# A change to a kernel

A Trainium2 kernel in raw Bass. Each change is traced through the code before it is run; then its result is given, and at the end why.

## The inputs

From the reference program:

~~~python
kernel_name = 'mk_hybrid_d1_jaxref_r8_fd46b3'
~~~

The reference program's inputs, by name, type and shape:

~~~text
L0_attn_a_X: float32 [1, 2048, 128]
L0_attn_a_Wq: float32 [4, 128, 128]
L0_attn_a_Wk: float32 [4, 128, 128]
L0_attn_a_Wv: float32 [4, 128, 128]
L0_attn_a_Wg: float32 [4, 128, 128]
L0_attn_a_Wo: float32 [4, 128, 128]
L0_attn_a_W1: float32 [4, 128, 256]
L0_attn_a_W2: float32 [4, 256, 128]
L0_attn_a_ln_scale: float32 [128]
L0_attn_a_ln_bias: float32 [128]
L0_attn_a_gn_scale: float32 [4, 128]
L0_attn_a_gn_bias: float32 [4, 128]
L0_attn_b_conv_w: float32 [128, 1, 4]
L0_attn_b_conv_b: float32 [128]
L0_attn_b_qk_w: float32 [256, 128]
L0_attn_b_v_w: float32 [256, 128]
L0_attn_b_g_w: float32 [256, 128]
L0_attn_b_g_b: float32 [256]
L0_attn_b_o_w: float32 [128, 256]
L0_attn_b_ln_g: float32 [128]
L0_attn_b_ln_b: float32 [128]
L0_attn_b_freqs: float32 [16, 16]
L0_attn_b_gamma: float32 [16, 1, 1]
L0_ffn_gate_w: float32 [8, 128]
L0_ffn_shared_gate: float32 [256, 128]
L0_ffn_shared_up: float32 [256, 128]
L0_ffn_shared_down: float32 [128, 256]
L0_ffn_r_gate: float32 [8, 256, 128]
L0_ffn_r_up: float32 [8, 256, 128]
L0_ffn_r_down: float32 [8, 128, 256]
~~~

## The kernel

This version passes the check below. Parts that the changes do not touch are left out, as marked.

~~~python
from contextlib import ExitStack
import numpy as np
import concourse.bass as bass
from concourse import mybir
ALU = mybir.AluOpType
ACT = mybir.ActivationFunctionType
AX = mybir.AxisListType
F32 = mybir.dt.float32
I32 = mybir.dt.int32
P = 128
T = 2048
NCH = T // P
D = 128
LAYERS, HEADS, DH, FA = 4, 8, 16, 256
QUARTER = HEADS // 2
GROUPS = NCH // 2
STEPS = LAYERS * GROUPS
EPS = 1e-5
RING = 4
# ... lines 20 to 30 left out
    earlier = (np.arange(P)[:, None] < np.arange(P)[None, :]).astype(np.float32)
# ... lines 32 to 62 left out
def wait(eng, sem, value):
    if isinstance(value, int) and value <= 0:
        return
    eng.wait_ge(sem, value)
# ... lines 67 to 70 left out
def build(nc, a, outs):
    ctx = ExitStack()
    with ctx:
# ... lines 74 to 84 left out
        banks = ctx.enter_context(nc.psum_tensor("banks", [P, 8, 512], F32))
        at = 3 * P + QUARTER + NCH
        route = {}
        for name, n in (("earlier", P), ("ones", P), ("rev", EXPERTS), ("tile_no", TILES),
                        ("restart", EXPERTS * NCH)):
            route[name] = small[:, at:at + n]
            at += n
        ffn_w = {
            "gate": sb("gate_sb", [P, EXPERTS]),
# ... lines 94 to 108 left out
        ow = {"qk": sb("qk_sb", [P, 256]), "v": sb("v_sb", [P, 2, P]), "g": sb("g_sb", [P, 2, P]),
# ... lines 110 to 150 left out
def retention(nc, a, xin, resid, out_stats, consts, small, banks, loaded_x, loaded_small, ffn_w, rows_in,
# ... lines 152 to 154 left out
    with ctx:
# ... lines 156 to 160 left out
        wo = sb("wo", [P, LAYERS, D])
# ... lines 162 to 182 left out
        qk = sb("qk", [P, RING, 2, 2, D])
        qkT = sb("qkT", [P, RING, 2, 2, P])
        qexp = sb("qexp", [P, 2, 2, QUARTER, P])
        ve = sb("ve", [P, RING, 2, 4, 2, 2, DH])
        th = sb("th", [P, RING, 2 * P])
        gate = sb("gate", [P, GROUPS, 2 * P])
        att = sb("att", [P, 2, HEADS, P])
        state = sb("state", [P, 2, D])
        kvm = sb("kvm", [P, 2, D])
        yT = sb("yT", [P, 2, P])
        yc = sb("yc", [P, RING, 2, D])
        sq = sb("sq", [P, 2, D])
        ynT = sb("ynT", [P, 2 * P])
        gyT = sb("gyT", [P, 2, P])
        hT = sb("hT", [P, 2, 2 * P])
        vmean = sb("vmean", [P, LAYERS, HEADS])
        zero_rows = sb("zero_rows", [P, TILES, ROW])
        b_qk, b_vg = banks[:, 0, :], banks[:, 1, :]
        b_att = banks[:, 2:4, :].rearrange("p b (h n) -> p (b h) n", n=P)
        b_y, b_sum, b_xz, b_t = banks[:, 4, :], banks[:, 5, :], banks[:, 6, :], banks[:, 7, :]
        s = {n: sem(n) for n in (
            "loaded_early_x", "loaded_early_rot", "loaded_first", "loaded_w", "loaded_ids", "zeroed", "halved",
            "start_chain", "start_rs", "resid_init",
            "qk_ready", "vg_ready", "qkt_ready", "att_ready", "kv_ready", "y_ready", "ytok_ready",
            "gyt_ready", "wo_ready", "xzt_ready", "w1_ready", "w2_ready",
            "v_mean", "v_centred",
            "qkT_sb", "qexp_act", "att_raw", "yT_sb", "yc_sb", "sq_ready", "ynT_sb", "xzT_sb", "v_sb",
            "hT_sb",
            "rot_sum", "att_masked_rest",
            "rot_ready", "gate_ready", "att_masked", "kv_taken", "state_ready",
            "var_ready", "bn_stats_done", "bn_aggr_done", "rs_chain", "rs_ready", "xz_ready",
            "yn_ready", "gy_ready", "yr_ready", "x_next", "joined")}
        EARLY = 4
        N_FIRST, N_W = 6, 12
        HALF = HEADS // 2
        def pair(t, g):
            p2 = (g & (GROUPS - 1)) * 2
            return t[:, bass.ds(p2, 2), :]
        def layer(g):
            return (g >> 3) & (LAYERS - 1)
        LAG = 7
        def run(step):
            def go(eng):
                for t in range(STEPS + LAG):
                    step(t, t % RING, lambda n: 0 <= t - n < STEPS)
            return go
        with nc.Block() as blk:
            @blk.sync
            def _(sp):
                x_by_chunk = a["X"].rearrange("b (c p) d -> p (b c) d", p=P)
                sp.dma_start(xin[:, 0:EARLY], x_by_chunk[:, 0:EARLY]).then_inc(s["loaded_early_x"], 16)
                sp.dma_start(small[:], a["small"]).then_inc(loaded_small, 16)
                for n, name in enumerate(("Wq", "Wk", "Wv", "Wg")):
                    sp.dma_start(wqkvg[:, 0, n, :], a[name][0]).then_inc(s["loaded_first"], 16)
                for at in range(EARLY, NCH, 4):
                    sp.dma_start(rot[:, :, at:at + 4], a["rot"][:, :, at:at + 4]).then_inc(s["loaded_w"], 16)
                for n, name in enumerate(("Wq", "Wk", "Wv", "Wg")):
                    sp.dma_start(wqkvg[:, 1:, n, :], a[name][1:].rearrange("l c d -> c l d")) \
                      .then_inc(s["loaded_w"], 16)
                sp.dma_start(wo[:], a["Wo"].rearrange("l c d -> c l d")).then_inc(s["loaded_w"], 16)
                sp.dma_start(w1[:], a["W1"].rearrange("l c f -> c l f")).then_inc(s["loaded_w"], 16)
                sp.dma_start(w2[:], a["W2"].rearrange("l (f c) d -> c l f d", c=P)).then_inc(s["loaded_w"], 16)
                sp.dma_start(ffn_w["gate"][:], a["gateT"]).then_inc(loaded_ffn, 16)
                sp.dma_start(ffn_w["s_gu"][:], a["s_gu"]).then_inc(loaded_ffn, 16)
                sp.dma_start(ffn_w["s_down"][:], a["s_down"]).then_inc(loaded_ffn, 16)
                sp.dma_start(ffn_w["routed"][:], a["routed"]).then_inc(loaded_ffn, 16)
                sp.dma_start(token_ids[:], a["token_ids"]).then_inc(s["loaded_ids"], 16)
                sp.wait_ge(s["zeroed"], 4)
                for rows in rows_in:
                    sp.dma_start(rows.rearrange("(j p) d -> p j d", p=P), zero_rows[:]) \
                      .then_inc(loaded_ffn, 16)
            @blk.scalar
            def _(act):
                act.dma_start(lnsb[:, 0:1], a["ln_scale"].rearrange("(c o) -> c o", o=1)) \
                   .then_inc(s["loaded_first"], 16)
                act.dma_start(lnsb[:, 1:2], a["ln_bias"].rearrange("(c o) -> c o", o=1)) \
                   .then_inc(s["loaded_first"], 16)
                act.dma_start(xin[:, EARLY:], a["X"].rearrange("b (c p) d -> p (b c) d", p=P)[:, EARLY:]) \
                   .then_inc(loaded_x, 16)
                act.dma_start(rot[:, :, 0:EARLY], a["rot"][:, :, 0:EARLY]).then_inc(s["loaded_early_rot"], 16)
                for n, name in enumerate(("gn_scale", "gn_bias")):
                    act.dma_start(gn[:, n], a[name]).then_inc(s["loaded_w"], 16)
                act.wait_ge(s["loaded_first"], 16 * N_FIRST)
                def raw_scores(g, c):
                    wait(act, s["y_ready"], 2 * g + c - 1)
                    wait(act, s["att_ready"], 2 * g + c + 1)
                    act.activation(att[:, c, HALF:HEADS], b_att[:, HALF:HEADS], ACT.Copy) \
                       .then_inc(s["att_raw"], 1)
                def step(t, u, on):
                    if on(4):
                        g, v = t - 4, (u - 4) % RING
                        wait(act, s["gyt_ready"], g - 3)
                        wait(act, s["ytok_ready"], g + 1)
                        act.activation(yc[:, v].rearrange("p a b -> p (a b)"), b_y[:, 0:256], ACT.Copy) \
                           .then_inc(s["yc_sb"], 1)
# ... lines 278 to 283 stand in the diff
                        wait(act, s["gyt_ready"], g + 1)
                        wait(act, s["gy_ready"], g)
                        act.activation(ynT[:], b_xz[:, 0:256], ACT.Identity,
                                       scale=gn[:, 0, layer(g):layer(g) + 1],
# ... lines 288 to 299 stand in the diff
                        wait(act, s["att_ready"], 2 * g - 2)
                        for hd in range(QUARTER):
                            ins = act.activation(qexp[:, v % 2, :, hd, :], qkT[:, v, 0], ACT.Copy,
                                                 scale=headmask[:, hd:hd + 1])
                        ins.then_inc(s["qexp_act"], 1)
                    lo, hi = (0 if on(0) else 2), (4 if on(6) else 2)
                    if hi > lo:
                        wait(act, s["xzt_ready"], t + 1)
                        if on(7):
                            wait(act, s["w1_ready"], t - 6)
                        if on(1):
                            wait(act, s["qk_ready"], t)
                        act.activation(xzT[:, lo:hi].rearrange("p a b -> p (a b)"),
                                       b_xz[:, lo * P:hi * P], ACT.Identity,
                                       scale=lnsb[:, 0:1], bias=lnsb[:, 1:2]).then_inc(s["xzT_sb"], 1)
                    if on(3):
                        g = t - 3
                        wait(act, s["y_ready"], 2 * g + 2)
                        wait(act, s["ytok_ready"], g)
                        act.activation(yT[:].rearrange("p a b -> p (a b)"), b_y[:, 0:256], ACT.Copy) \
                           .then_inc(s["yT_sb"], 1)
                    if on(0):
                        g, v = t, u
                        wait(act, s["vg_ready"], g + 1)
                        wait(act, s["y_ready"], 2 * g - 6)
                        wait(act, s["gate_ready"], g - 3)
                        for c in range(2):
                            src = b_vg[:, c * P:c * P + P].rearrange("p (q j d) -> p q j d", q=4, j=2)
                            dst = ve[:, v, c].rearrange("p q e j d -> p q (e j) d")[:, :, 0:4:3, :]
                            act.activation(dst, src, ACT.Copy)
                        act.activation(th[:, v], b_vg[:, 256:512], ACT.Tanh, scale=0.5).then_inc(s["v_sb"], 1)
                    if on(2):
                        raw_scores(t - 2, 0)
                    if on(6):
                        g = t - 6
                        wait(act, s["w1_ready"], g + 1)
                        wait(act, s["w2_ready"], g)
                        act.activation(hT[:].rearrange("p a b -> p (a b)"), b_t, ACT.Gelu_apprx_tanh) \
                           .then_inc(s["hT_sb"], 1)
                run(step)(act)
            @blk.gpsimd
            def _(pool):
                pool.memset(ve[:], 0.0).then_inc(s["zeroed"], 1)
                pool.memset(state[:], 0.0).then_inc(s["zeroed"], 1)
                pool.memset(zero_rows[:, :, 0:D], 0.0).then_inc(s["zeroed"], 1)
                pool.wait_ge(loaded_small, 16)
                def masked(g, c):
                    wait(pool, s["att_raw"], 2 * g + c + 1)
                    pool.tensor_tensor(att[:, c, HALF:HEADS], att[:, c, HALF:HEADS],
                                       spread(causal.unsqueeze(1), 1, HALF), ALU.mult) \
                        .then_inc(s["att_masked_rest"], 1)
                def step(t, u, on):
                    if t == 4:
                        pool.wait_ge(s["loaded_ids"], 16)
                        pool.tensor_copy(zero_rows[:, :, D:ROW].bitcast(I32),
                                         token_ids[:, NCH:].unsqueeze(2)) \
                            .then_inc(s["zeroed"], 1)
                    if on(3):
                        masked(t - 3, 1)
                    if isinstance(t, int) and t == 2:
                        pool.wait_ge(s["loaded_w"], 16 * N_W)
                        pool.tensor_scalar(gn[:], gn[:], 0.5, None, ALU.mult).then_inc(s["halved"], 1)
                    if on(1):
                        g, v = t - 1, (u - 1) % RING
                        wait(pool, s["rot_ready"], g + 1)
                        wait(pool, s["kv_ready"], g - 3)
                        wait(pool, s["qkt_ready"], g - 3)
                        pool.tensor_tensor(qk[:, v].rearrange("p a b c -> p (a b c)"),
                                           cosq[:].rearrange("p a b -> p (a b)"),
                                           sinq[:].rearrange("p a b -> p (a b)"), ALU.add) \
                            .then_inc(s["rot_sum"], 1)
                    if on(2):
                        masked(t - 2, 0)
                run(step)(pool)
            @blk.tensor
            def _(pe):
                pe.wait_ge(s["loaded_first"], 16 * N_FIRST)
                pe.wait_ge(loaded_small, 16)
                pe.wait_ge(s["zeroed"], 2)
                def scores(g, v, c):
                    wait(pe, s["qexp_act"], g + 1)
                    wait(pe, s["att_raw"], 2 * g + c)
                    wait(pe, s["att_masked"], 2 * g + c)
                    for hh in range(2):
                        rows = slice(64 * hh, 64 * hh + 64)
                        ins = pe.matmul(b_att[:, 4 * hh:4 * hh + 4, :], qkT[rows, v, 1, c],
                                        qexp[rows, v % 2, c], start=True, stop=True)
                    ins.then_inc(s["att_ready"], 1)
                def outputs(g, v, c):
                    wait(pe, s["state_ready"], 2 * g + c)
                    if c == 0:
                        wait(pe, s["yc_sb"], g)
                    wait(pe, s["att_masked_rest"], 2 * g + c + 1)
                    wait(pe, s["att_masked"], 2 * g + c + 1)
                    out = b_y[:, c * P:c * P + P]
                    pe.matmul(out, state[:, c], qkT[:, v, 0, c], start=True, stop=False,
                              skip_group_check=True)
                    for e in range(2):
                        for q in range(4):
                            ins = pe.matmul(out[32 * q:32 * q + 32, :],
                                            ve[:, v, c, q, e].rearrange("p j d -> p (j d)"),
                                            att[:, c, 2 * q + e, :], start=False, stop=(e == 1),
                                            skip_group_check=True)
# ... lines 403 to 409 stand in the diff
                        wait(pe, s["xzT_sb"], t)
                        wait(pe, s["yn_ready"], g + 1)
# ... lines 412 to 444 stand in the diff
                            wait(pe, s["ynT_sb"], t - 4)
                        wait(pe, s["xz_ready"], t + 1)
                        for n in range(lo, hi):
                            ins = pe.transpose(b_xz[:, n * P:n * P + P], xz[:, n], eye)
                        ins.then_inc(s["xzt_ready"], 1)
                    if on(3):
                        outputs(t - 3, w, 1)
                    if on(2):
                        scores(t - 2, (u - 2) % RING, 0)
                    if on(0):
                        wait(pe, s["xzT_sb"], t + 1)
                        wait(pe, s["v_centred"], 2 if t >= GROUPS // 2 else 1)
                        wait(pe, s["gate_ready"], t)
                        for c in range(2):
                            pe.matmul(b_vg[:, c * P:c * P + P], xzT[:, c], wqkvg[:, layer(t), 2, :],
                                      start=True, stop=True)
                        pe.matmul(b_vg[:, 256:512], wqkvg[:, layer(t), 3, :], xzT[:, 0:2],
                                  start=True, stop=True).then_inc(s["vg_ready"], 1)
                    if on(3):
                        wait(pe, s["yT_sb"], t - 2)
                        for c in range(2):
# ... lines 466 to 472 stand in the diff
                                            w1[:, layer(t - 6), f * P:f * P + P], xzT[:, 2:4],
                                            start=True, stop=True)
                        ins.then_inc(s["w1_ready"], 1)
                    if on(0):
                        wait(pe, s["rot_ready"], t)
                        for c in range(2):
# ... lines 479 to 499 stand in the diff
                        for n in range(4):
                            ins = pe.transpose(b_t[:, n * P:n * P + P], qk[:, v, n % 2, n // 2], eye)
                        ins.then_inc(s["qkt_ready"], 1)
                run(step)(pe)
            @blk.vector
            def _(dve):
                dve.memset(mv[:], 1.0).then_inc(s["start_chain"], 1)
                dve.memset(vv[:], 1.0).then_inc(s["start_chain"], 1)
                dve.wait_ge(s["start_chain"], 2)
                def input_statistics(part, lo, hi, links):
                    for c in range(lo, hi):
                        ins = dve.bn_stats(stats0[:, c], xin[:, c])
                    ins.then_inc(s["start_chain"], 1)
                    dve.wait_ge(s["start_chain"], links + 1)
                    for c in range(lo, hi):
                        ins = dve.bn_aggr(mv0[:, c], stats0[:, c])
                    ins.then_inc(s["start_chain"], 1)
                    dve.wait_ge(s["start_chain"], links + 2)
                    dve.tensor_scalar(v0[:, lo:hi], mv0[:, lo:hi, 1], EPS, None, ALU.add) \
                       .then_inc(s["start_chain"], 1)
                    dve.wait_ge(s["start_chain"], links + 3)
                    rsqrt(dve, v0[:, lo:hi], y0[:, lo:hi], t0[:, lo:hi], s["start_chain"], links + 3,
                          s["start_rs"], rs0[:, lo:hi])
                def normalise_input(part, lo, hi):
                    dve.wait_ge(s["start_rs"], part + 1)
                    for c in range(lo, hi):
                        ins = dve.tensor_scalar(resid[:, c], xin[:, c], mv0[:, c, 0:1], rs0[:, c:c + 1],
                                                ALU.subtract, ALU.mult)
                    ins.then_inc(s["resid_init"], 1)
                    dve.wait_ge(s["resid_init"], part + 1)
                def centre_values(part, lo, hi):
                    wv = wqkvg[:, lo:hi, 2, :].rearrange("p l (a d) -> p l a d", d=DH)
                    mean = vmean[:, lo:hi]
                    dve.tensor_reduce(mean, wv, AX.X, ALU.add).then_inc(s["v_mean"], 1)
                    dve.wait_ge(s["v_mean"], part + 1)
                    for l in range(lo, hi):
                        ins = dve.scalar_tensor_tensor(
                            out=wqkvg[:, l, 2, :].rearrange("p (a d) -> p a d", d=DH),
                            in0=spread(vmean[:, l].unsqueeze(2), 2, DH), scalar=-1.0 / DH,
                            in1=wqkvg[:, l, 2, :].rearrange("p (a d) -> p a d", d=DH),
                            op0=ALU.mult, op1=ALU.add)
                    ins.then_inc(s["v_centred"], 1)
                dve.wait_ge(s["loaded_early_x"], 16)
                input_statistics(0, 0, EARLY, 2)
                normalise_input(0, 0, EARLY)
                dve.wait_ge(s["zeroed"], 2)
                dve.wait_ge(s["loaded_first"], 16 * N_FIRST)
                centre_values(0, 0, 1)
                def masked(g, c):
                    wait(dve, s["y_ready"], 2 * g + c - 1)
                    wait(dve, s["att_ready"], 2 * g + c + 1)
                    dve.tensor_tensor(att[:, c, 0:HALF], b_att[:, 0:HALF],
                                      spread(causal.unsqueeze(1), 1, HALF), ALU.mult).then_inc(s["att_masked"], 1)
                def chunk_decay(g, c):
                    return decay[:, bass.ds((g & (GROUPS - 1)) * 2 + c, 1)]
# ... lines 555 to 561 stand in the diff
                    wait(dve, s["kv_taken"], 2 * g + c + 1)
                    wait(dve, s["state_ready"], 2 * g + c)
                    wait(dve, s["y_ready"], 2 * g + c)
                    dve.scalar_tensor_tensor(out=state[:, 1 - c], in0=state[:, c],
                                             scalar=chunk_decay(g, c), in1=kvm[:, c],
                                             op0=ALU.mult, op1=ALU.add).then_inc(s["state_ready"], 1)
                def gates(g, v):
                    wait(dve, s["v_sb"], g + 1)
                    dve.scalar_tensor_tensor(
                        out=gate[:, g % GROUPS], in0=th[:, v], scalar=1.0, in1=b_vg[:, 256:512],
                        op0=ALU.add, op1=ALU.mult).then_inc(s["gate_ready"], 1)
                def mlp_added(g):
                    wait(dve, s["w2_ready"], g + 1)
                    x0 = pair(resid, g)
                    dve.tensor_tensor(x0, b_sum[:, 0:256].rearrange("p (c d) -> p c d", c=2), x0,
                                      ALU.add).then_inc(s["x_next"], 1)
                def rotate_cos(g):
                    wait(dve, s["rot_sum"], g)
                    wait(dve, s["qk_ready"], g + 1)
                    p2 = (g & (GROUPS - 1)) * 2
                    dve.tensor_tensor(cosq[:], b_qk.rearrange("p (c n) -> p c n", c=2),
                                      rot[:, 0, bass.ds(p2, 2), :], ALU.mult)
                def rotate_sin(g):
                    p2 = (g & (GROUPS - 1)) * 2
                    other = b_qk.rearrange("p (n e) -> p n e", e=2)[:, :, ::-1]
                    dve.tensor_tensor(
                        sinq[:].rearrange("p c (n e) -> p (c n) e", e=2), other,
                        rot[:, 1].rearrange("p c (n e) -> p (c n) e", e=2)[:, bass.ds(p2 * P, 256), :],
                        ALU.mult).then_inc(s["rot_ready"], 1)
                def step(t, u, on):
                    if isinstance(t, int) and t == 1:
                        dve.wait_ge(loaded_x, 16)
                        input_statistics(1, EARLY, NCH, 2 + 3 + RS_LINKS)
                        dve.wait_ge(loaded_small, 16)
                        dve.wait_ge(s["loaded_early_rot"], 16)
                    if isinstance(t, int) and t == EARLY // 2:
                        normalise_input(1, EARLY, NCH)
                        dve.wait_ge(s["loaded_w"], 16 * N_W)
                        centre_values(1, 1, LAYERS)
                    lo, hi = (0 if on(0) else 2), (4 if on(6) else 2)
                    if on(0):
                        wait(dve, s["x_next"], t - 7)
                    if on(3):
                        masked(t - 3, 0)
                    if on(0):
                        for c in range(2):
                            ins = dve.bn_stats(stats[:, c], resid[:, bass.ds((t & 7) * 2 + c, 1), :])
                    if on(6):
                        g = t - 6
                        x2 = pair(resid, g)
                        wait(dve, s["wo_ready"], g + 1)
                        dve.tensor_tensor(x2, b_sum[:, 0:256].rearrange("p (c d) -> p c d", c=2), x2,
                                          ALU.add).then_inc(s["yr_ready"], 1)
                    if on(6):
                        wait(dve, s["yr_ready"], t - 5)
                    if on(6):
                        for c in range(2):
                            ins = dve.bn_stats(stats[:, 2 + c],
                                               resid[:, bass.ds(((t - 6) & 7) * 2 + c, 1), :])
                    if hi > lo:
                        ins.then_inc(s["bn_stats_done"], 1)
                    if on(4):
                        wait(dve, s["sq_ready"], t - 3)
                        dve.tensor_reduce(mv[:, 4:20, 1], sq[:].rearrange("p c (a d) -> p (c a) d", d=DH),
                                          AX.X, ALU.add).then_inc(s["var_ready"], 1)
                    chain = RS_LINKS + 1
                    if hi > lo:
                        wait(dve, s["bn_stats_done"], t + 1)
                    if hi > lo:
                        for n in range(lo, hi):
                            ins = dve.bn_aggr(mv[:, n], stats[:, n])
                        ins.then_inc(s["bn_aggr_done"], 1)
                        wait(dve, s["bn_aggr_done"], t + 1)
                    if on(4):
                        wait(dve, s["var_ready"], t - 3)
                    dve.tensor_scalar(vv[:], mv[:, :, 1], EPS, None, ALU.add).then_inc(s["rs_chain"], 1)
# ... lines 638 to 643 stand in the diff
                        next(newton)
                        keys_values(t - 3, 1)
                        next(newton)
                        new_state(t - 3, 0)
# ... lines 648 to 653 stand in the diff
                    if hi > lo:
                        wait(dve, s["xzt_ready"], t)
                        for n in range(lo, hi):
                            g = t if n < 2 else t - 6
                            ins = dve.tensor_scalar(xz[:, n], resid[:, bass.ds((g & 7) * 2 + n % 2, 1), :],
# ... lines 659 to 674 stand in the diff
                           .then_inc(s["yn_ready"], 1)
                    if on(1):
                        rotate_cos(t - 1)
                        rotate_sin(t - 1)
                    if on(3):
                        new_state(t - 3, 1)
                    if isinstance(t, int) and t >= STEPS:
                        for g in ([GROUPS - LAG - 1] if t == STEPS else []) + [GROUPS - LAG + t - STEPS]:
                            dve.wait_ge(s["x_next"], STEPS - GROUPS + g + 1)
                            p2 = slice(2 * g, 2 * g + 2)
                            dve.tensor_tensor(xin[:, p2], xin[:, p2], resid[:, p2], ALU.add) \
                               .then_inc(s["joined"], 1)
                            dve.wait_ge(s["joined"], g + 1)
                            for c in range(2 * g, 2 * g + 2):
                                dve.bn_stats(out_stats[:, c], xin[:, c])
                run(step)(dve)
def ffn_semaphores(nc, ctx):
    names = ("ones_set", "aggr_done", "rs_chain", "rs_ready", "xn_ready", "xnT_psum",
             "xnT_ready", "logits_ready", "route_chain", "hot_ready", "ranks_ready", "slot_ready",
             "expert_ready", "top_ready", "score_tanh", "xs_ready", "gate_psum", "up_psum", "gate_silu", "hs_ready",
             "shared_ready", "shared_added", "scattered", "xt_psum", "xtT_ready",
             "gu_ready", "silr_ready", "hr_ready", "y_psum", "yt_ready",
             "added", "out_stored", "wt_ready", "wt_rest")
    one = {n: ctx.enter_context(nc.semaphore("ffn_" + n)) for n in names}
    ring = {n: [ctx.enter_context(nc.semaphore(f"ffn_{n}{r}")) for r in range(RING)]
            for n in ("stored", "gathered")}
    ring["x_loaded"] = [ctx.enter_context(nc.semaphore(f"ffn_x_loaded{r}")) for r in range(XT_RING)]
    return {"one": one, **ring}
def clear_ffn_semaphores(pool, sems):
    for name, one in sems["one"].items():
        if name != "scattered":
            pool.sem_clear(one)
    for one in sems["x_loaded"] + sems["gathered"]:
        pool.sem_clear(one)
def ffn(nc, call, x, stats, w, rows_in, rows_back, token_ids, eye, route, banks, loaded_ffn, sems, tables,
        outs):
    BLK = 4
    ctx = ExitStack()
    with ctx:
        def sb(name, shape, dt=F32):
            return ctx.enter_context(nc.sbuf_tensor(f"ffn{call}_{name}", shape, dt))
        mv = sb("mv", [P, NCH, 2])
        var, vy, vt, rs = (sb(n, [P, NCH]) for n in ("var", "vy", "vt", "rs"))
        xn = sb("xn", [P, NCH, D])
        xnT = sb("xnT", [P, NCH, P])
        top_logit = sb("top_logit", [P, NCH])
        tied = sb("tied", [P, NCH, EXPERTS])
        first = sb("first", [P, NCH])
        hot = sb("hot", [P, EXPERTS, NCH])
        upto = sb("upto", [P, EXPERTS, NCH])
        place = sb("place", [P, EXPERTS, NCH])
        ntiles, tiles_upto, tiles_before, all_one = (sb(n, [P, EXPERTS]) for n in
                                                     ("ntiles", "tiles_upto", "tiles_before", "all_one"))
        slot_f = sb("slot_f", [P, NCH])
        slot = sb("slot", [P, NCH], mybir.dt.uint32)
        past = sb("past", [P, TILES, EXPERTS])
        expert_f = sb("expert_f", [P, TILES])
        expert_of = sb("expert_of", [P, TILES], I32)
        score = sb("score", [P, NCH])
        xs = sb("xs", [P, NCH, ROW])
        sil = sb("sil", [P, 2, 512])
        hs = sb("hs", [P, 2, 2, 512])
        s, x_loaded, stored, gathered = (sems[n] for n in ("one", "x_loaded", "stored", "gathered"))
        xt = sb("xt", [P, XT_RING, ROW])
        xtT = sb("xtT", [P, 2, P])
        wt = sb("wt", [P, WT_RING, 2 * FE + 2 * D])
        silr = sb("silr", [P, 2, FE])
        hr = sb("hr", [P, RING, FE])
        yt = sb("yt", [P, RING, D])
        yg = sb("yg", [P, NCH, D])
        ACT_COLS = 512
        LAG = 3
        LOADS = 6
        stored_before = call * 16 * TILES // RING
        def run(step):
            def go(eng):
                for t in range(TILES + LAG):
                    step(t, t % RING, t // RING, lambda lag: 0 <= t - lag < TILES)
            return go
        with nc.Block() as blk:
            @blk.sync
            def _(sp):
# ... lines 757 to 759 left out
                def step(t, u, k, on):
                    if on(0):
                        v = t % XT_RING
                        if t >= XT_RING:
                            sp.wait_ge(stored[u], stored_before + (t - XT_RING) // RING * 16 + 16)
# ... lines 765 to 768 left out
                for r in range(RING):
                    sp.wait_ge(stored[r], stored_before + 16 * TILES // RING)
# ... lines 771 to 782 left out
            def _(pool):
# ... lines 784 to 793 left out
                for j in range(TILES):
                    pool.wait_ge(s["yt_ready"], j + 1)
                    token = xt[:, j % XT_RING, D:ROW].bitcast(mybir.dt.uint32)
                    pool.indirect_dma_start(
                        rows_back, bass.IndirectOffsetOnAxis(ap=token, axis=0),
                        yt[:, j % RING], None).then_inc(stored[j % RING], 16)
            @blk.scalar
            def _(act):
                for b in range(NCH // 4):
                    act.wait_ge(s["xnT_psum"], b + 1)
                    act.activation(xnT[:, 4 * b:4 * b + 4].rearrange("p a b -> p (a b)"), banks[:, b, :],
                                   ACT.Copy).then_inc(s["xnT_ready"], 1)
# ... lines 806 to 814 left out
                def weights(t):
                    e = act.value_load(expert_of[0:1, t:t + 1], min_val=0, max_val=EXPERTS - 1)
                    wait(act, s["y_psum"], t - WT_RING + 1)
                    act.activation(wt[:, t % WT_RING, 0:ACT_COLS], w["routed"][:, bass.ds(e, 1), 0:ACT_COLS],
                                   ACT.Copy).then_inc(s["wt_ready"], 1)
                for t in range(AHEAD):
                    weights(t)
                def step(t, u, k, on):
                    if on(0):
# ... lines 824 to 826 left out
                        act.activation(xtT[:, v], banks[:, v, 0:P], ACT.Copy).then_inc(s["xtT_ready"], 1)
# ... lines 828 to 839 left out
            def _(pe):
# ... lines 841 to 846 left out
                def logits(b):
                    pe.wait_ge(s["xnT_ready"], b + 1)
                    for c in range(4 * b, 4 * b + 4):
                        ins = pe.matmul(banks[:, 4, c * EXPERTS:(c + 1) * EXPERTS], xnT[:, c], w["gate"][:],
# ... lines 851 to 891 left out
                def step(t, u, k, on):
# ... lines 893 to 908 left out
                    if on(3):
# ... lines 910 to 912 left out
                        for f in range(2):
                            ins = pe.matmul(banks[:, 4 + v, 0:P], hr[:, j % RING, f * P:f * P + P],
# ... lines 915 to 919 left out
            def _(dve):
# ... lines 921 to 994 left out
                for b in range(NCH // BLK):
                    if b + 1 < NCH // BLK:
# ... lines 997 to 999 left out
                        elif tables:
                            tables.whole_turns(dve, b - 1)
                    elif tables:
# ... lines 1003 to 1011 left out
                def step(t, u, k, on):
                    if on(1):
                        j, v = t - 1, (u + 1) % 2
                        wait(dve, s["silr_ready"], j + 1)
                        wait(dve, s["y_psum"], j - RING + 1)
                        dve.tensor_tensor(hr[:, j % RING], silr[:, v], banks[:, 2 + v, FE:2 * FE], ALU.mult) \
                           .then_inc(s["hr_ready"], 1)
                    if on(3):
                        j, v, r = t - 3, (u + 1) % 2, (u - 3) % RING
                        wait(dve, s["y_psum"], j + 1)
                        wait(dve, stored[r], stored_before + j // RING * 16)
# ... lines 1023 to 1037 left out
def oscillator(nc, a, x, stats, eye, banks, w, tabs, ffn_sems):
# ... lines 1039 to 1043 left out
    with ctx:
# ... lines 1045 to 1067 left out
        on = sb("on", [P, 2, 4, D])
# ... lines 1069 to 1082 left out
        with nc.Block() as blk:
# ... lines 1084 to 1112 left out
            def _(act):
                act.wait_ge(s["edges"], 3)
                act.wait_ge(s["halved"], 1)
                def transposed(b):
                    act.wait_ge(s["xt_psum"], b + 1)
                    act.activation(xT[:, 3 + W * b:3 + W * b + W], banks[:, XT_BANKS[b], :], ACT.Copy) \
# ... lines 1119 to 1123 left out
                def squares(b):
# ... lines 1125 to 1130 left out
                    act.activation(qn[:, b % 2].rearrange("p a b -> p (a b)"), raw, ACT.Copy) \
                       .then_inc(s["raw_ready"], 1)
                def gate(b):
# ... lines 1134 to 1139 left out
                def by_channel(b):
                    act.wait_ge(s["qt_psum"], b + 1)
                    act.activation(qT[:, :, 1 + W * b:1 + W * b + W], banks[:, 2:4, :], ACT.Copy) \
# ... lines 1143 to 1150 left out
                gate(0)
                squares(1)
                for b in range(NB):
# ... lines 1154 to 1157 left out
                    if b + 1 < NB:
                        gate(b + 1)
            @blk.tensor
            def _(pe):
# ... lines 1162 to 1176 left out
                def queries_keys(b):
# ... lines 1178 to 1181 left out
                    elif b > 1:
                        pe.wait_ge(s["qT_ready"], b - 1)
                    for c in range(4):
                        at = W * b + c * P
                        ins = pe.matmul(banks[:, 2 + c // 2, (c % 2) * 256:(c % 2) * 256 + 256],
                                        xc[:, at:at + P], w["qk"][:], start=True, stop=True)
# ... lines 1188 to 1248 left out
            def _(dve):
# ... lines 1250 to 1283 left out
                def normalise(b):
# ... lines 1285 to 1291 left out
                    newton = rsqrt_steps(dve, ss[:], sy[:], st[:], s["q_chain"], at + 1, s["q_rs"], srs[:])
                    if b >= 1:
                        next(newton)
                        gated(b - 1)
                    for _ in newton:
# ... lines 1297 to 1310 left out
                def norm_out(b, between):
# ... lines 1312 to 1323 left out
                    for _ in rsqrt_steps(dve, ov[:], oy[:], ot[:], s["o_chain"], n + 3, s["o_rs"], ors[:]):
                        next(between, None)
# ... lines 1326 to 1340 left out
                for b in range(NB + 2):
                    if b < NB:
                        normalise(b)
                    elif b == NB:
# ... lines 1345 to 1355 left out
class OscillatorTables:
# ... lines 1357 to 1373 left out
    def load(self, sp):
# ... lines 1375 to 1378 left out
        for n in ("qk", "v", "g", "o", "conv_w", "g_b"):
# ... lines 1380 to 1432 left out
    def whole_turns(self, dve, part):
# ... lines 1434 to 1437 left out
        elif part == 1:
# ... lines 1439 to 1461 left out
def kernel(**inputs):
# ... lines 1463 to 1471 left out
    sh = [np.asarray(inputs["L0_ffn_shared_" + n]) for n in ("gate", "up", "down")]
    ro = [np.asarray(inputs["L0_ffn_r_" + n]) for n in ("gate", "up", "down")]
# ... lines 1474 to 1498 left out
~~~

## The check

Each version is built for the chip and then run in the instruction-level simulator with its race detector on. The run must end, and the outputs must be finite and agree with the reference within bounds. A version can fail by a data race, a semaphore race, a deadlock, NaN or inf, wrong values, a read of memory that it has not written, or a refusal by the build. The simulator fills memory that was never written with NaN and refuses most reads of bytes that still belong to an earlier tile.

## Change 1, to the kernel above

~~~diff
--- before.py
+++ after.py
@@ -278,6 +278,12 @@
                         wait(act, s["yc_sb"], g + 1)
                         wait(act, s["var_ready"], g)
                         act.activation(sq[:], yc[:, v], ACT.Square, scale=DH ** -0.5).then_inc(s["sq_ready"], 1)
+                    if on(2):
+                        g, v = t - 2, (u - 2) % RING
+                        wait(act, s["qkt_ready"], g + 1)
+                        wait(act, s["y_ready"], 2 * g - 6)
+                        act.activation(qkT[:, v].rearrange("p a b c -> p (a b c)"), b_t, ACT.Copy) \
+                           .then_inc(s["qkT_sb"], 1)
                     if on(5):
                         g = t - 5
                         wait(act, s["halved"], 1)
@@ -288,12 +294,6 @@
                                        bias=gn[:, 1, layer(g):layer(g) + 1]).then_inc(s["ynT_sb"], 1)
                     if on(3):
                         raw_scores(t - 3, 1)
-                    if on(2):
-                        g, v = t - 2, (u - 2) % RING
-                        wait(act, s["qkt_ready"], g + 1)
-                        wait(act, s["y_ready"], 2 * g - 6)
-                        act.activation(qkT[:, v].rearrange("p a b c -> p (a b c)"), b_t, ACT.Copy) \
-                           .then_inc(s["qkT_sb"], 1)
                     if on(2):
                         g, v = t - 2, (u - 2) % RING
                         wait(act, s["qkT_sb"], g + 1)
@@ -403,7 +403,7 @@
                     ins.then_inc(s["y_ready"], 1)
                 def step(t, u, on):
                     w = (u - 3) % RING
-                    if isinstance(t, int) and t == 5:
+                    if t == 5:
                         pe.wait_ge(s["loaded_w"], 16 * N_W)
                     if on(5):
                         g, v = t - 5, (u - 5) % RING
@@ -412,33 +412,36 @@
                         for c in range(2):
                             ins = pe.transpose(b_xz[:, c * P:c * P + P], yc[:, v, c], eye)
                         ins.then_inc(s["gyt_ready"], 1)
-                    if on(3):
-                        scores(t - 3, w, 1)
-                    if on(3):
-                        g = t - 3
-                        wait(pe, s["v_sb"], g + 1)
-                        if on(6):
-                            wait(pe, s["yr_ready"], t - 5)
-                        for c in range(2):
-                            plain = ve[:, w, c].rearrange("p q e j d -> p q (e j) d")[:, :, 0:4:3, :]
-                            ins = pe.matmul(b_sum[:, c * P:c * P + P], qk[:, w, c, 1], plain,
-                                            start=True, stop=True)
-                        ins.then_inc(s["kv_ready"], 1)
-                    if on(3):
-                        outputs(t - 3, w, 0)
                     if on(7):
                         g = t - 7
-                        if on(3):
-                            wait(pe, s["kv_taken"], 2 * t - 4)
-                        else:
-                            wait(pe, s["yr_ready"], min(t - 5, STEPS))
-                            wait(pe, s["x_next"], g)
+                        wait(pe, s["yr_ready"], min(t - 5, STEPS))
                         wait(pe, s["hT_sb"], g + 1)
                         for c in range(2):
                             for f in range(2):
                                 ins = pe.matmul(b_sum[:, c * P:c * P + P], hT[:, f, c * P:c * P + P],
                                                 w2[:, layer(g), f, :], start=(f == 0), stop=(f == 1))
                         ins.then_inc(s["w2_ready"], 1)
+                    if on(3):
+                        g = t - 3
+                        wait(pe, s["v_sb"], g + 1)
+                        wait(pe, s["qkT_sb"], min(t - 1, STEPS))
+                        for c in range(2):
+                            plain = ve[:, w, c].rearrange("p q e j d -> p q (e j) d")[:, :, 0:4:3, :]
+                            ins = pe.matmul(b_t[:, c * P:c * P + P], qk[:, w, c, 1], plain,
+                                            start=True, stop=True)
+                        ins.then_inc(s["kv_ready"], 1)
+                    if on(3):
+                        scores(t - 3, w, 1)
+                    if on(3):
+                        outputs(t - 3, w, 0)
+                    if on(5):
+                        g = t - 5
+                        wait(pe, s["x_next"], t - 6)
+                        wait(pe, s["gy_ready"], g + 1)
+                        for c in range(2):
+                            ins = pe.matmul(b_sum[:, c * P:c * P + P], gyT[:, c],
+                                            wo[:, layer(g), :], start=True, stop=True)
+                        ins.then_inc(s["wo_ready"], 1)
                     lo, hi = (0 if on(0) else 2), (4 if on(6) else 2)
                     if hi > lo:
                         if on(5):
@@ -466,7 +469,10 @@
                             ins = pe.transpose(b_y[:, c * P:c * P + P], yT[:, c], eye)
                         ins.then_inc(s["ytok_ready"], 1)
                     if on(6):
-                        wait(pe, s["qkT_sb"], min(t - 1, STEPS))
+                        if on(3):
+                            wait(pe, s["kv_taken"], 2 * t - 4)
+                        elif on(2):
+                            wait(pe, s["qkT_sb"], min(t - 1, STEPS))
                         wait(pe, s["xzT_sb"], t + 1)
                         for f in range(2):
                             ins = pe.matmul(b_t[:, 256 * f:256 * f + 256],
@@ -479,21 +485,12 @@
                             ins = pe.matmul(b_qk[:, 256 * c:256 * c + 256], xzT[:, c],
                                             wqkvg[:, layer(t), 0:2, :], start=True, stop=True)
                         ins.then_inc(s["qk_ready"], 1)
-                    if on(5):
-                        g = t - 5
-                        if on(7):
-                            wait(pe, s["x_next"], t - 6)
-                        elif on(3):
-                            wait(pe, s["kv_taken"], 2 * t - 4)
-                        wait(pe, s["gy_ready"], g + 1)
-                        for c in range(2):
-                            ins = pe.matmul(b_sum[:, c * P:c * P + P], gyT[:, c],
-                                            wo[:, layer(g), :], start=True, stop=True)
-                        ins.then_inc(s["wo_ready"], 1)
                     if on(1):
                         g, v = t - 1, (u - 1) % RING
                         if on(6):
                             wait(pe, s["hT_sb"], t - 5)
+                        elif on(3):
+                            wait(pe, s["kv_taken"], 2 * t - 4)
                         elif on(2):
                             wait(pe, s["qkT_sb"], t - 1)
                         wait(pe, s["rot_sum"], g + 1)
@@ -555,7 +552,7 @@
                 def keys_values(g, c):
                     wait(dve, s["state_ready"], 2 * g + c - 1)
                     wait(dve, s["kv_ready"], g + 1)
-                    dve.scalar_tensor_tensor(out=kvm[:, c], in0=b_sum[:, c * P:c * P + P],
+                    dve.scalar_tensor_tensor(out=kvm[:, c], in0=b_t[:, c * P:c * P + P],
                                              scalar=chunk_decay(g, c), in1=block,
                                              op0=ALU.mult, op1=ALU.mult).then_inc(s["kv_taken"], 1)
                 def new_state(g, c):
@@ -638,6 +635,9 @@
                     dve.wait_ge(s["rs_chain"], chain * t + 1)
                     newton = rsqrt_steps(dve, vv[:], vy[:], vt[:], s["rs_chain"], chain * t + 1,
                                          s["rs_ready"], rs[:])
+                    if on(7):
+                        next(newton)
+                        mlp_added(t - 7)
                     if on(3):
                         next(newton)
                         keys_values(t - 3, 0)
@@ -648,6 +648,13 @@
                     if on(1):
                         next(newton)
                         gates(t - 1, (u - 1) % RING)
+                    if on(5):
+                        next(newton)
+                        g = t - 5
+                        wait(dve, s["ynT_sb"], g + 1)
+                        wait(dve, s["wo_ready"], g)
+                        dve.tensor_tensor(gyT[:].rearrange("p a b -> p (a b)"), ynT[:], gate[:, g % GROUPS],
+                                          ALU.mult).then_inc(s["gy_ready"], 1)
                     for _ in newton:
                         pass
                     dve.wait_ge(s["rs_ready"], t + 1)
@@ -659,16 +666,8 @@
                                                     mv[:, n, 0:1], rs[:, n:n + 1],
                                                     ALU.subtract, ALU.mult)
                         ins.then_inc(s["xz_ready"], 1)
-                    if on(5):
-                        g = t - 5
-                        wait(dve, s["ynT_sb"], g + 1)
-                        wait(dve, s["wo_ready"], g)
-                        dve.tensor_tensor(gyT[:].rearrange("p a b -> p (a b)"), ynT[:], gate[:, g % GROUPS],
-                                          ALU.mult).then_inc(s["gy_ready"], 1)
                     if on(3):
                         masked(t - 3, 1)
-                    if on(7):
-                        mlp_added(t - 7)
                     if on(4):
                         yv = yc[:, (u - 4) % RING].rearrange("p c (a d) -> p (c a) d", d=DH)
                         dve.tensor_tensor(yv, yv, spread(rs[:, 4:20].unsqueeze(2), 2, DH), ALU.mult) \
~~~

### Trace

1. The diff, hunk by hunk.
- ACT: the `qkT[:, v]` copy out of `b_t` (bank 7, `qkT_sb`) moves ahead of the `ynT` activation.
- PE top: `isinstance` is dropped at `t == 5`.
- PE body: `w2` into `b_sum` (bank 5) moves ahead of kv and loses its `kv_taken` and `x_next` waits. kv goes to `b_t`, gains a `qkT_sb` wait and loses the `yr_ready` wait. `wo` moves ahead of the `xz` transposes with wait `x_next, t - 6`.
- PE `w1`: waits `kv_taken` when `on(3)`.
- PE `qkT` transposes: gain `elif on(3)` on `kv_taken`.
- DVE: `keys_values` reads `b_t`; `mlp_added(t-7)` and the `gyT` product move inside the newton generator.

2. Constants: STEPS = 4*8 = 32, LAG 7, so t runs 0..38. Python ints drive every step, so dropping `isinstance` changes nothing.

3. Bank 7 at start-up. At t=1, PE transposes qk(0). At t=2, transposing qk(1) waits `qkT_sb` 1, which is the ACT copy of group 0. At t=3, kv(0) waits `qkT_sb, min(2,32)` = 2, so group 1 is already copied. The transposes of qk(2) then take `elif on(3)` and wait `kv_taken` 2*3-4 = 2, both reads of kv(0). The cycle is closed for t=3..5.

4. Bank 7 in the middle, t=10. Start: `b_t` holds transposes of qk(8), issued at t=9 after `hT_sb` 4. kv(7) waits `qkT_sb` 9, which is the copy of group 8. `w1`(4) waits `kv_taken` 16 = 2*7+2. hT(4) waits `w1_ready` 5. Transposes of qk(9) wait `hT_sb, t - 5` = 5. Each overwrite follows its last reader, on DVE or ACT. The same waits keep two engines off the bank at once, so no collision arises.

5. Bank 7 in the tail. At t=33, kv(30) waits `qkT_sb` 32 and no transposes follow. At t=34, could kv(31) overwrite hT(27)'s input? `w2` at the top of that step waits `hT_sb, g + 1` = 28, so no. At t=35, `on(3)` and `on(2)` are false: `w1`(29) follows `w2`'s wait `hT_sb` 29, and kv(31) was taken before `w1`(28). The tail closes.

6. Bank 5, first trips. t=5: wo(0) writes. t=6: wo(1) waits `x_next, 0`, which is skipped, and the old `yr_ready` wait is gone. Can it overwrite wo(0) before `yr`(0) reads it? It waits `gy_ready` 2. DVE step 6 issues yr(0), then executes `wait(dve, s["yr_ready"], t - 5)` = 1, and only later issues `gyT`(1). `gy_ready` 2 therefore implies the read is finished.

7. Bank 5, middle, t=10: `w2`(3) waits `yr_ready` 5, the read of wo(4) from step 9. `mlp_added(3)` waits `w2_ready` 4. wo(5) waits `x_next` 4, which is `mlp_added(3)`. Strict alternation holds.

8. Bank 5, last trip, t=38, where `wait(pe, s["x_next"], g)` was removed. At t=37, w2(30) writes and no wo follows, since t-5 = 32. At t=38, w2(31) waits `yr_ready` min(33,32) = 32, and yr(31) precedes `mlp_added(30)` in DVE step 37. That wait alone does not cover the read. The second wait is `hT_sb` 32. hT(31) needs w1(31), which waits `xzT_sb` 38; that needs `xzt_ready` 38, then `xz_ready` 38, issued by DVE in step 37.
`xz` now comes after the newton loop, hence after `mlp_added(30)`. The Trainium skill's engine-queue text calls VectorE strict FIFO, and its DRAIN text says the next op starts only after the pipe empties. This is a PSUM read preceding a later instruction's completion, not a same-engine RAW, so the chain covers it. The kernel relies on the same FIFO order for `rotate_cos`, whose completion is carried by `rotate_sin`. Before the change, `mlp_added` sat after `xz`, which explains why the explicit wait existed. The removal is sound.

9. Deadlock check across one middle step, t=10.
- PE yc transposes: `xzT_sb` 10 and `yn_ready` 6, both from step 9.
- PE w2(3): yr(4), before the newton loop, needing wo(4) from PE step 9; and hT(3) from ACT step 9.
- ACT yc(6), sq(6), qkT(8): `ytok_ready` 7, `qkt_ready` 9, `y_ready` 10, all from PE step 9 or earlier. So kv's `qkT_sb` 9 does not depend on PE step 10.
- PE scores(7,1): `att_raw` 15 from ACT step 9, `att_masked` 15 from the start of DVE step 10.
- DVE: mlp_added(3) after w2, keys_values(7) after kv, new_state(7,0) after `y_ready` 14, and gates(9) after `v_sb` 10 from ACT step 9.
- DVE `gyT`(5): `ynT_sb` 6. ACT issues it after qkT(8), needing `gyt_ready` 6 (top of PE step 10) and `gy_ready` 5 (step 9).
- PE outputs(7,0): `state_ready` 14, `yc_sb` 7, masks from step 9 and the start of step 10.
- PE wo(5): `x_next` 4 and `gy_ready` 6, neither needing anything later on PE.
- PE xz transposes: after the newton loop. PE w1: `kv_taken` 16, already met.
No back edge appears.

10. `resid` under the earlier `mlp_added(t-7)`: it updates pair (t+1)&7. `xz` reads pairs t&7 and (t+2)&7, so they are disjoint. The next step's `bn_stats` of pair (t+1)&7 waits `x_next` t-6. The tail joins wait `x_next` 24+g+1; at t=32, g=0 and 1 wait 25 and 26, both supplied by step 32. The operand's previous write, yr(t-7), was waited for one step earlier.

11. `gyT`, `ynT` and `gate`. Overwriting `gyT` waits `wo_ready, g`; overwriting `ynT` waits `gy_ready, g`. `gates` writes slot (t-1)%8 and the product reads (t-5)%8. All are intact.

12. Other kv readers. `ve` slot reuse waits `y_ready, 2 * g - 6`, and kv still precedes outputs of its group on PE. Pool reuse of `qk` waits `kv_ready, g - 3`. `qkT` reuse at t-2 waits `y_ready` 2t-10, the end of outputs(t-6). Moving the ACT copy leaves these waits attached.

13. Legality: kv writes fp32 columns 0..255 of one bank, each matmul a complete `start=True, stop=True` group, so cleared bits spoil no open sum. `keys_values` has one PSUM tensor, `b_t`, with `block` in SBUF. No allocation changes.

14. Generator count: a full step now calls `next(newton)` up to six times, against four before. The body of `rsqrt_steps` and `RS_LINKS` are left out, so whether six yields exist cannot be shown. An exhausted generator would break the build; nothing printed indicates that.

15. Weighing: no fault is found in either bank, the rings or the wait graph. The riskiest access is w2(31) on `b_sum` at t=38, closed by `hT_sb` 32 through `xz_ready` 38, issued after `mlp_added(30)`. The unseen yield count is the remaining doubt. The forecast is a pass.

Verdict before the run: it passes the check (chance of passing: 88 in 100).

### Result

The version passed the check.

## Why change 1 passed

A near version failed with a data race:

~~~text
PsumBankConflict: PSUM bank conflict (core 0): PE WRITE(banks) and the earlier DVE READ(banks) both use PSUM bank 5, partitions 0-31, and nothing orders them: the earlier instruction is DVE instruction #240 and engine PE is only synchronized with DVE instructions through #235.
Prior Instruction I-4673 : DVE TensorTensor wait:S[wo_ready]>=2 out=[dt.float32@resid_set+256:[[2048, 128], [1, 256]]] in=[dt.float32@banks_set+2560:[[4096, 128], [1, 256]], dt.float32@resid_set+256:[[2048, 128], [1, 256]]] op=AluOpType.add  update:S[yr_ready]++1
[cut]
~~~

From that version to this one:

~~~diff
--- before.py
+++ after.py
@@ -415,5 +415,5 @@
                     if on(7):
                         g = t - 7
-                        wait(pe, s["yr_ready"], min(t - 6, STEPS))
+                        wait(pe, s["yr_ready"], min(t - 5, STEPS))
                         wait(pe, s["hT_sb"], g + 1)
                         for c in range(2):
~~~

Bank 5 (`b_sum`) is the tightest place. `w2` now comes before kv and `wo` in the PE step, right after the last step's `wo(t-6)`, whose result DVE reads in `yr(t-6)`. That read raises `yr_ready` to t-5, so `wait(pe, s["yr_ready"], min(t - 5, STEPS))` is the exact count.

The near version waited for t-6. At t=7 that is 1, met by the read of `wo(0)`. The message names DVE's `TensorTensor` with `wait:S[wo_ready]>=2`, reading the banks at offset 2560 (bank 5) and adding into `resid` at offset 256 (pair 1). That is the read of `wo(1)`, which raises `yr_ready` to 2. `w2(0)` could write meanwhile; it is likely the PE write, which the message does not identify. With t-5 the wait is 2.

Before the change, `wait(pe, s["kv_taken"], 2 * t - 4)` protected `w2`: DVE issues `keys_values(t-3)` after that read.

The other half is `wait(pe, s["x_next"], t - 6)`: `wo(t-5)` follows `mlp_added(t-7)`. At t=38 `w2(31)` has `hT_sb` 32 behind it, reached through `xz_ready` 38, which DVE issues after `mlp_added(30)`. The deciding rule comes from the Trainium skill's PSUM page and the message: two engines on one bank and quadrant must be ordered.

On a chip. No chip run of this version is shown, and a pass in the simulator leaves that open.

The trace in hindsight. The forecast was right. Step 7 decided it: `yr_ready` 5 before `w2(3)`, then `x_next` 4 before `wo(5)`. The near run confirms the exact count. Step 8 is false in "the next op starts only after the pipe empties": the VectorE page adds that a next op that is not held starts earlier. The chain there needs only VectorE's FIFO completion order. Step 14 rested on the left-out `rsqrt_steps`; the count of six `next(newton)` calls is right, and the pass settles that the generator yields often enough for the build.

To carry over. When a matmul group moves earlier in a pipelined step and loses an indirect wait, recount its new direct wait against the last reader of that PSUM bank at the first trip, since a count one too low still builds and, where no other wait covers that read, races.
